# A change to a kernel

A Trainium2 kernel in raw Bass. Each change is traced through the code before it is run; then its result is given, and at the end why.

## The inputs

From the reference program:

~~~python
kernel_name = 'mk_dlrm_tower_d1_rec_r8_52bc2c'
~~~

The reference program's inputs, by name, type and shape:

~~~text
dense_ctx: float32 [2048, 16]
ids: int32 [2048, 32]
tbl_0: float32 [1250, 64]
tbl_1: float32 [1000, 64]
tbl_2: float32 [125000, 64]
tbl_3: float32 [1000, 64]
tbl_4: float32 [125000, 64]
tbl_5: float32 [1250, 64]
tbl_6: float32 [12500, 64]
tbl_7: float32 [125000, 64]
tbl_8: float32 [1000, 64]
tbl_9: float32 [1250, 64]
tbl_10: float32 [1250, 64]
tbl_11: float32 [12500, 64]
tbl_12: float32 [12500, 64]
tbl_13: float32 [1000, 64]
tbl_14: float32 [1250, 64]
tbl_15: float32 [12500, 64]
tbl_16: float32 [12500, 64]
tbl_17: float32 [1000, 64]
tbl_18: float32 [1000, 64]
tbl_19: float32 [12500, 64]
tbl_20: float32 [12500, 64]
tbl_21: float32 [1000, 64]
tbl_22: float32 [12500, 64]
tbl_23: float32 [1000, 64]
tbl_24: float32 [1250, 64]
tbl_25: float32 [1000, 64]
tbl_26: float32 [1250, 64]
tbl_27: float32 [1250, 64]
tbl_28: float32 [1000, 64]
tbl_29: float32 [1250, 64]
tbl_30: float32 [1000, 64]
tbl_31: float32 [1000, 64]
W_top1: float32 [544, 512]
b_top1: float32 [512]
W_top2: float32 [512, 256]
b_top2: float32 [256]
W_top3: float32 [256, 1]
L0_rec_kernels: float32 [496, 64, 64]
~~~

## The kernel

This version passes the check below.

~~~python
from contextlib import ExitStack
import concourse.bass as bass
from concourse import mybir
ALU = mybir.AluOpType
ACT = mybir.ActivationFunctionType
F32 = mybir.dt.float32
F32R = mybir.dt.float32r
I32 = mybir.dt.int32
P = 128
FEATURES = 32
D = 64
BATCH = 2048
DENSE = 16
H1 = 512
H2 = 256
CHUNK = 512
CHUNKS = BATCH // CHUNK
TILES = CHUNK // P
ROWS = FEATURES // 2
UNITS = [(m, a) for m in range(ROWS) for a in range(m + 1)]
NU = len(UNITS)
NB = NU // 2
LEFT = FEATURES - 1
KGROUPS = sum(2 * m + 1 for m in range(ROWS))
KBLOCK = 4
KBLOCKS = KGROUPS // KBLOCK
KCOLS = KBLOCK * P
KSLOTS = 4
GSLOTS = 4
XSLOTS = 4
TSLOTS = 3
PSLOTS = 4
ZGROUPS = 64
ZBANKS = -(-2 * NU // ZGROUPS)
Z_LAST_ROWS = 2 * (2 * NU % ZGROUPS) // 4
PAIR_PAD = 32
def unit_at(m, a):
    return m * (m + 1) // 2 + a
def k_groups(u):
    m, a = UNITS[u]
    return [m * m + 2 * a] if a == m else [m * m + 2 * a, m * m + 2 * a + 1]
K_LAST_UNIT = [next(u for u in range(NU) if KBLOCK * b + KBLOCK - 1 in k_groups(u)) for b in range(KBLOCKS)]
MLP_STEPS = ("h1 first", "h1 second", "h2", "y")
MLP_AT = {0: "h1 first", 2: "h1 second", 6: "h2", 9: "y"}
def chunk_order(first):
    order = [("turn", 0)] if first else [("turn", 0), ("turn", 1)]
    for u, (m, a) in enumerate(UNITS):
        if first:
            turn = m + 1 if a == max(0, m - 3) else ROWS
        else:
            turn = m + 2 if a == 0 else ROWS
            if u in MLP_AT:
                order.append(("mlp", MLP_AT[u]))
        if turn < ROWS:
            order.append(("turn", turn))
        order.append(("unit", u))
        if u % 2 == 1 and u >= 3:
            order.append(("sum", (u - 3) // 2))
    return order + [("sum", NB - 1), ("dense", 0)]
def psum_slots(first):
    users = [e for e in chunk_order(first) if e[0] in ("unit", "mlp")]
    return {e: (n % TSLOTS, users[n - TSLOTS] if n >= TSLOTS else None) for n, e in enumerate(users)}
K_SPLIT_AT = {}
for _b in range(KSLOTS, KBLOCKS):
    K_SPLIT_AT.setdefault(K_LAST_UNIT[_b - KSLOTS] + 1, []).append(_b)
def wait(eng, sem, c, per_chunk, n):
    if isinstance(c, int) and c * per_chunk + n <= 0:
        return
    eng.wait_ge(sem, c * per_chunk + n)
def program(nc, ids, dense, tables, kg, w1, w2, columns, y):
    ctx = ExitStack()
    with ctx:
        def sb(name, shape, dt=F32):
            return ctx.enter_context(nc.sbuf_tensor(name, shape, dt))
        def sem(name):
            return ctx.enter_context(nc.semaphore(name))
        x_hi = sb("x_hi", [P, LEFT, CHUNK], F32R)
        x_lo = sb("x_lo", [P, LEFT, CHUNK], F32R)
        x_pair = sb("x_pair", [P, XSLOTS, CHUNK])
        x_rows = sb("x_rows", [P, GSLOTS, TILES, 2 * D])
        k_ring = sb("k_ring", [P, KSLOTS, KCOLS], F32R)
        product = sb("product", [P, PSLOTS, 2, CHUNK])
        w1_sb = sb("w1_sb", [P, ZBANKS, H1])
        w2_sb = sb("w2_sb", [P, H1 // P, H2])
        columns_sb = sb("columns_sb", [P, H1 // P + 2 * (H2 // P)])
        b1_sb, b2_sb, w3_sb = columns_sb[:, 0:4], columns_sb[:, 4:6], columns_sb[:, 6:8]
        z_sb = sb("z_sb", [P, ZBANKS, CHUNK])
        h1_sb = sb("h1_sb", [P, H1 // P, CHUNK])
        h2_sb = sb("h2_sb", [P, H2 // P, CHUNK])
        ident = sb("ident", [P, P])
        selector = sb("selector", [P, 62])
        ids_sb = sb("ids_sb", [P, FEATURES * TILES], I32)
        dense_sb = sb("dense_sb", [P, TILES, PAIR_PAD])
        k_raw = h1_sb
        y_sb = h1_sb[0:1, 0, :]
        ps_t = ctx.enter_context(nc.psum_tensor("ps_t", [P, 2 * TSLOTS, CHUNK], F32))
        ps_z = ctx.enter_context(nc.psum_tensor("ps_z", [P, CHUNK], F32))
        ps_x = ctx.enter_context(nc.psum_tensor("ps_x", [P, CHUNK], F32))
        k_store = nc.dram_tensor("k_store", (P, KGROUPS * P), F32, kind="Internal").ap()
        weights_in = sem("weights_in")
        ones_set = sem("ones_set")
        consts_set = sem("consts_set")
        selector_set = sem("selector_set")
        ids_in = sem("ids_in")
        dense_in = sem("dense_in")
        gathered = [sem(f"gathered{s}") for s in range(GSLOTS)]
        may_gather = sem("may_gather")
        turned = sem("turned")
        hi_ready = sem("hi_ready")
        lo_ready = sem("lo_ready")
        x_ready = sem("x_ready")
        pair_ready = sem("pair_ready")
        k_raw_in = [sem(f"k_raw_in{s}") for s in range(KSLOTS)]
        k_hi_ready = sem("k_hi_ready")
        k_split = sem("k_split")
        k_stored = [sem(f"k_stored{s}") for s in range(KSLOTS)]
        k_loaded = [sem(f"k_loaded{s}") for s in range(KSLOTS)]
        t_ready = sem("t_ready")
        product_ready = sem("product_ready")
        sums_done = sem("sums_done")
        dense_free = sem("dense_free")
        z_copied = sem("z_copied")
        h1_summed = sem("h1_summed")
        h1_ready = sem("h1_ready")
        h2_summed = sem("h2_summed")
        h2_ready = sem("h2_ready")
        y_summed = sem("y_summed")
        y_ready = sem("y_ready")
        y_stored = sem("y_stored")
        WEIGHTS = 3 * 16
        block = ctx.enter_context(nc.Block())
        @block.sync
        def _(sp):
            for b in range(KBLOCKS + 2):
                if b < KBLOCKS:
                    if b >= KSLOTS:
                        sp.wait_ge(k_split, b - KSLOTS + 1)
                    for half in range(2):
                        sp.dma_start(k_raw[half * D:half * D + D, b % KSLOTS, :],
                                     kg[:, b * KCOLS:(b + 1) * KCOLS]).then_inc(k_raw_in[b % KSLOTS], 16)
                if b == 1:
                    sp.dma_start(w1_sb[:], w1.rearrange("(k p) n -> p k n", p=P)).then_inc(weights_in, 16)
                    sp.dma_start(w2_sb[:], w2.rearrange("(k p) n -> p k n", p=P)).then_inc(weights_in, 16)
                    sp.dma_start(columns_sb[:], columns).then_inc(weights_in, 16)
                if b >= 2:
                    o = b - 2
                    sp.wait_ge(k_split, o + 1)
                    sp.dma_start(k_store[:, o * KCOLS:(o + 1) * KCOLS],
                                 k_ring[:, o % KSLOTS, :].bitcast(F32)).then_inc(k_stored[o % KSLOTS], 16)
            for s in range(KSLOTS):
                sp.wait_ge(k_stored[s], 16 * (KBLOCKS // KSLOTS))
            with sp.Fori(1, CHUNKS) as c:
                for b in range(KBLOCKS):
                    if b < KSLOTS:
                        wait(sp, t_ready, c - 1, NU, K_LAST_UNIT[KBLOCKS + b - KSLOTS] + 1)
                    else:
                        wait(sp, t_ready, c, NU, K_LAST_UNIT[b - KSLOTS] + 1)
                    sp.dma_start(k_ring[:, b % KSLOTS, :].bitcast(F32),
                                 k_store[:, b * KCOLS:(b + 1) * KCOLS]).then_inc(k_loaded[b % KSLOTS], 16)
        @block.gpsimd
        def _(pool):
            nc.gpsimd.memset(ident[:], 1.0).then_inc(ones_set, 1)
            pool.wait_ge(ones_set, 1)
            nc.gpsimd.affine_select(out=ident[:], in_=ident[:], compare_op=ALU.is_equal, fill=0.0, base=0,
                                    pattern=[[-1, P]], channel_multiplier=1).then_inc(consts_set, 1)
            pool.wait_ge(consts_set, 1)
            with pool.Fori(0, CHUNKS) as c:
                pool.dma_start(ids_sb[:], ids[bass.ds(c * P, P), :]).then_inc(ids_in, 16)
                pool.wait_ge(ids_in, c * 16 + 16)
                pool.sem_inc(may_gather, 1)
                for m in range(ROWS):
                    if m >= GSLOTS:
                        pool.wait_ge(turned, c * ROWS + m - GSLOTS + 1)
                        pool.sem_inc(may_gather, 1)
                    for f in (2 * m, 2 * m + 1):
                        for t in range(TILES):
                            n = f * TILES + t
                            at = (f % 2) * D
                            nc.gpsimd.indirect_dma_start(
                                x_rows[:, m % GSLOTS, t, at:at + D], None, tables[f],
                                bass.IndirectOffsetOnAxis(ap=ids_sb[:, n:n + 1], axis=0),
                            ).then_inc(gathered[m % GSLOTS], 16)
                pool.wait_ge(dense_free, c + 1)
                pool.dma_start(dense_sb[:, :, Z_LAST_ROWS:Z_LAST_ROWS + DENSE],
                               dense[bass.ds(c * P, P), :].rearrange("p (t k) -> p t k", k=DENSE),
                               ).then_inc(dense_in, 16)
                pool.wait_ge(turned, c * ROWS + ROWS)
        def chunk_tensor(pe, c, first):
            slots = psum_slots(first)
            def turn(m):
                uses = ROWS // GSLOTS
                wait(pe, gathered[m % GSLOTS], c, 32 * TILES * uses, 32 * TILES * (m // GSLOTS + 1))
                wait(pe, pair_ready, c, ROWS, m)
                for t in range(TILES):
                    ins = pe.transpose(ps_x[:, t * P:(t + 1) * P], x_rows[:, m % GSLOTS, t, :], ident[:])
                ins.then_inc(turned, 1)
            def slot_free(user):
                slot, before = slots[user]
                if before is None:
                    wait(pe, product_ready, c, NU, 0)
                elif before[0] == "unit":
                    wait(pe, product_ready, c, NU, before[1] + 1)
                elif before[1] == "h1 first":
                    wait(pe, h1_ready, c, H1 // P, 2 - H1 // P)
                elif before[1] == "h1 second":
                    wait(pe, h1_ready, c, H1 // P, 0)
                elif before[1] == "h2":
                    wait(pe, h2_ready, c, H2 // P, 0)
                else:
                    wait(pe, y_ready, c, 1, 0)
                return slot
            def stage1(u):
                m, a = UNITS[u]
                slot = slot_free(("unit", u))
                if a == m:
                    wait(pe, x_ready, c, LEFT, 2 * m + 1)
                elif a == m - 1:
                    wait(pe, x_ready, c, LEFT, 2 * m)
                for g, k in enumerate(k_groups(u)):
                    b, at = divmod(k, KBLOCK)
                    if at == 0:
                        if first:
                            pe.wait_ge(k_split, b + 1)
                        else:
                            wait(pe, k_loaded[b % KSLOTS], c - 1, 16 * (KBLOCKS // KSLOTS),
                                 16 * (b // KSLOTS + 1))
                    weights = k_ring[:, b % KSLOTS, at * P:(at + 1) * P]
                    bank = ps_t[:, 2 * slot + g, :]
                    pe.matmul(bank, weights, x_hi[:, 2 * a + g, :], start=True, stop=False)
                    ins = pe.matmul(bank, weights, x_lo[:, 2 * a + g, :], start=False, stop=True)
                ins.then_inc(t_ready, 1)
            def stage2(n):
                wait(pe, product_ready, c, NU, 2 * n + 2)
                bank, at = divmod(4 * n, ZGROUPS)
                if at == 0:
                    wait(pe, z_copied, c, ZBANKS, bank)
                pair = at // 4
                for k in range(4):
                    u, g = 2 * n + k // 2, k % 2
                    m, a = UNITS[u]
                    moving = x_pair[:, m % XSLOTS, :] if a == m and g == 1 else product[:, u % PSLOTS, g, :]
                    ins = pe.matmul(ps_z[32 * k:32 * k + 32, :], selector[:, 30 - 2 * pair:62 - 2 * pair],
                                    moving, start=(pair == 0),
                                    stop=(pair == ZGROUPS // 4 - 1 or (n == NB - 1 and k > 0)))
                ins.then_inc(sums_done, 1)
            def add_dense():
                wait(pe, dense_in, c, 16, 16)
                for t in range(TILES):
                    ins = pe.matmul(ps_z[0:32, t * P:(t + 1) * P], dense_sb[:, t, :], ident[:],
                                    start=False, stop=(t == TILES - 1))
                ins.then_inc(dense_free, 1)
            for what, n in chunk_order(first):
                if what == "turn":
                    turn(n)
                elif what == "unit":
                    stage1(n)
                elif what == "sum":
                    stage2(n)
                elif what == "mlp":
                    mlp_tensor(pe, c - 1, n, slot_free((what, n)))
                else:
                    add_dense()
        def mlp_tensor(pe, c, step, slot):
            if step in ("h1 first", "h1 second"):
                for bank in range(2):
                    n = bank + 2 * (step == "h1 second")
                    for k in range(ZBANKS):
                        if n == 0:
                            wait(pe, z_copied, c, ZBANKS, k + 1)
                        ins = pe.matmul(ps_t[:, 2 * slot + bank, :], w1_sb[:, k, n * P:(n + 1) * P],
                                        z_sb[:, k, :], start=(k == 0), stop=(k == ZBANKS - 1))
                    ins.then_inc(h1_summed, 1)
            elif step == "h2":
                for n in range(H2 // P):
                    for k in range(H1 // P):
                        if n == 0:
                            wait(pe, h1_ready, c, H1 // P, k + 1)
                        ins = pe.matmul(ps_t[:, 2 * slot + n, :], w2_sb[:, k, n * P:(n + 1) * P],
                                        h1_sb[:, k, :], start=(k == 0), stop=(k == H1 // P - 1))
                    ins.then_inc(h2_summed, 1)
            else:
                for k in range(H2 // P):
                    wait(pe, h2_ready, c, H2 // P, k + 1)
                    ins = pe.matmul(ps_t[0:1, 2 * slot, :], w3_sb[:, k:k + 1], h2_sb[:, k, :],
                                    start=(k == 0), stop=(k == H2 // P - 1))
                ins.then_inc(y_summed, 1)
        @block.tensor
        def _(pe):
            pe.wait_ge(consts_set, 1)
            pe.wait_ge(selector_set, 3)
            chunk_tensor(pe, 0, True)
            pe.wait_ge(weights_in, WEIGHTS)
            with pe.Fori(1, CHUNKS) as c:
                chunk_tensor(pe, c, False)
            pe.wait_ge(product_ready, CHUNKS * NU)
            for slot, step in enumerate(MLP_STEPS):
                if slot >= TSLOTS:
                    pe.wait_ge(h1_ready, CHUNKS * (H1 // P))
                mlp_tensor(pe, CHUNKS - 1, step, slot % TSLOTS)
        def chunk_vector(dve, c, first):
            slots = psum_slots(first)
            def split_x(m):
                for f in range(2 * m, min(2 * m + 2, LEFT)):
                    lanes = slice((f % 2) * D, (f % 2) * D + D)
                    wait(dve, hi_ready, c, LEFT, f + 1)
                    dve.tensor_tensor(x_lo[lanes, f, :], x_pair[lanes, m % XSLOTS, :], x_hi[lanes, f, :],
                                      ALU.subtract).then_inc(lo_ready, 1)
            def split_k(b):
                dve.wait_ge(k_hi_ready, b + 1)
                dve.tensor_tensor(k_ring[D:P, b % KSLOTS, :], k_raw[D:P, b % KSLOTS, :],
                                  k_ring[D:P, b % KSLOTS, :], ALU.subtract).then_inc(k_split, 1)
            def multiply(u):
                m, a = UNITS[u]
                wait(dve, t_ready, c, NU, u + 1)
                if a == 0:
                    wait(dve, pair_ready, c, ROWS, m + 1)
                if u >= PSLOTS:
                    wait(dve, sums_done, c, NB, (u - PSLOTS) // 2 + 1)
                elif u == 0 and not first:
                    wait(dve, sums_done, c, NB, 0)
                slot = 2 * slots[("unit", u)][0]
                right = x_pair[:, m % XSLOTS, :]
                if a == m:
                    ins = dve.tensor_tensor(product[:, u % PSLOTS, 0, :], ps_t[:, slot, :], right, ALU.mult)
                else:
                    ins = dve.tensor_tensor(product[:, u % PSLOTS, :, :], ps_t[:, slot:slot + 2, :],
                                            x_pair[:, m % XSLOTS:m % XSLOTS + 1, :].to_broadcast([P, 2, CHUNK]),
                                            ALU.mult)
                ins.then_inc(product_ready, 1)
            if first:
                for b in range(KSLOTS):
                    split_k(b)
            turned_pairs = []
            for what, n in chunk_order(first):
                if what == "unit":
                    while turned_pairs and turned_pairs[0] <= UNITS[n][0]:
                        split_x(turned_pairs.pop(0))
                    multiply(n)
                if what in ("unit", "mlp"):
                    while turned_pairs:
                        split_x(turned_pairs.pop(0))
                if what == "turn":
                    turned_pairs.append(n)
                elif what == "unit" and first:
                    for b in K_SPLIT_AT.get(n, []):
                        split_k(b)
        @block.vector
        def _(dve):
            dve.memset(selector[:], 0.0).then_inc(selector_set, 1)
            dve.memset(dense_sb[:], 0.0).then_inc(dense_free, 1)
            dve.wait_ge(selector_set, 1)
            dve.memset(selector[0:D, 30:31], 1.0).then_inc(selector_set, 1)
            dve.memset(selector[D:P, 31:32], 1.0).then_inc(selector_set, 1)
            chunk_vector(dve, 0, True)
            with dve.Fori(1, CHUNKS) as c:
                chunk_vector(dve, c, False)
        def chunk_scalar(act, c, first):
            slots = psum_slots(first)
            def copy_x(m):
                wait(act, turned, c, ROWS, m + 1)
                if m >= XSLOTS:
                    last = unit_at(m - XSLOTS, m - XSLOTS)
                    wait(act, product_ready, c, NU, last + 1)
                    wait(act, sums_done, c, NB, last // 2 + 1)
                elif m == 0 and not first:
                    wait(act, product_ready, c, NU, 0)
                    wait(act, sums_done, c, NB, 0)
                pair = x_pair[:, m % XSLOTS, :]
                act.copy(pair, ps_x[:]).then_inc(pair_ready, 1)
                wait(act, pair_ready, c, ROWS, m + 1)
                features = range(2 * m, min(2 * m + 2, LEFT))
                own = [slice((f % 2) * D, (f % 2) * D + D) for f in features]
                other = [slice((1 - f % 2) * D, (1 - f % 2) * D + D) for f in features]
                for f, lanes in zip(features, own):
                    act.copy(x_hi[lanes, f, :], pair[lanes, :]).then_inc(hi_ready, 1)
                for f, lanes, far in zip(features, own, other):
                    act.copy(x_hi[far, f, :], pair[lanes, :])
                for f, lanes, far in zip(features, own, other):
                    wait(act, lo_ready, c, LEFT, f + 1)
                    act.copy(x_lo[far, f, :], x_lo[lanes, f, :]).then_inc(x_ready, 1)
            def round_k(b):
                wait(act, k_raw_in[b % KSLOTS], 0, 0, 32 * (b // KSLOTS + 1))
                if b >= KSLOTS:
                    act.wait_ge(t_ready, K_LAST_UNIT[b - KSLOTS] + 1)
                    act.wait_ge(k_stored[b % KSLOTS], 16 * (b // KSLOTS))
                act.copy(k_ring[:, b % KSLOTS, :], k_raw[:, b % KSLOTS, :]).then_inc(k_hi_ready, 1)
            def copy_z(k):
                if k < ZBANKS - 1:
                    wait(act, sums_done, c, NB, (k + 1) * ZGROUPS // 4)
                else:
                    wait(act, dense_free, c, 1, 2)
                act.copy(z_sb[:, k, :], ps_z[:]).then_inc(z_copied, 1)
            if first:
                for b in range(KSLOTS):
                    round_k(b)
            for what, n in chunk_order(first):
                if what == "turn":
                    copy_x(n)
                elif what == "unit" and first:
                    for b in K_SPLIT_AT.get(n, []):
                        round_k(b)
                elif what == "sum" and (n + 1) % (ZGROUPS // 4) == 0:
                    copy_z((n + 1) // (ZGROUPS // 4) - 1)
                elif what == "mlp":
                    mlp_scalar(act, c - 1, n, slots[(what, n)][0])
                elif what == "dense":
                    copy_z(ZBANKS - 1)
                    if not first:
                        wait(act, y_stored, c, 16, 0)
        def mlp_scalar(act, c, step, slot):
            if step in ("h1 first", "h1 second"):
                for bank in range(2):
                    n = bank + 2 * (step == "h1 second")
                    wait(act, h1_summed, c, H1 // P, n + 1)
                    act.activation(h1_sb[:, n, :], ps_t[:, 2 * slot + bank, :], ACT.Relu,
                                   bias=b1_sb[:, n:n + 1]).then_inc(h1_ready, 1)
            elif step == "h2":
                for n in range(H2 // P):
                    wait(act, h2_summed, c, H2 // P, n + 1)
                    act.activation(h2_sb[:, n, :], ps_t[:, 2 * slot + n, :], ACT.Relu,
                                   bias=b2_sb[:, n:n + 1]).then_inc(h2_ready, 1)
            else:
                wait(act, y_summed, c, 1, 1)
                act.copy(y_sb, ps_t[0:1, 2 * slot, :]).then_inc(y_ready, 1)
                wait(act, y_ready, c, 1, 1)
                act.dma_start(y[:, bass.ds(c * CHUNK, CHUNK)], y_sb).then_inc(y_stored, 16)
        @block.scalar
        def _(act):
            chunk_scalar(act, 0, True)
            act.wait_ge(weights_in, WEIGHTS)
            with act.Fori(1, CHUNKS) as c:
                chunk_scalar(act, c, False)
            for slot, step in enumerate(MLP_STEPS):
                mlp_scalar(act, CHUNKS - 1, step, slot % TSLOTS)
            act.wait_ge(y_stored, 16 * CHUNKS)
def pair_index(i, j):
    return i * (FEATURES - 1) - i * (i - 1) // 2 + j - i - 1
def kernel(**inputs):
    import numpy as np
    import concourse.bacc as bacc
    from concourse.bass_utils import run_bass_kernel_spmd
    k = np.asarray(inputs["L0_rec_kernels"])
    kg = np.zeros((D, KGROUPS, 2, D), k.dtype)
    w1 = np.asarray(inputs["W_top1"])
    w1_rows = np.zeros((ZBANKS * P, H1), w1.dtype)
    for u, (m, a) in enumerate(UNITS):
        for g in range(2):
            n = 2 * u + g
            row = (n // ZGROUPS) * P + (n % 4) * 32 + 2 * ((n % ZGROUPS) // 4)
            for half in range(2):
                i, j = 2 * a + g, 2 * m + half
                if a == m and g == 1:
                    w1_rows[row + half] = w1[j]
                elif i < j:
                    kg[:, k_groups(u)[g], half] = k[pair_index(i, j)]
                    w1_rows[row + half] = w1[FEATURES + pair_index(i, j)]
    dense_row = (ZBANKS - 1) * P + Z_LAST_ROWS
    w1_rows[dense_row:dense_row + DENSE] = w1[-DENSE:]
    ids = np.asarray(inputs["ids"]).reshape(CHUNKS, TILES, P, FEATURES).transpose(0, 2, 3, 1)
    dense = np.asarray(inputs["dense_ctx"]).reshape(CHUNKS, TILES, P, DENSE).transpose(0, 2, 1, 3)
    columns = np.concatenate([np.asarray(inputs[n]).reshape(-1, P) for n in ("b_top1", "b_top2", "W_top3")]).T
    arrays = {
        "ids": np.ascontiguousarray(ids).reshape(CHUNKS * P, FEATURES * TILES),
        "dense": np.ascontiguousarray(dense).reshape(CHUNKS * P, TILES * DENSE),
        "kg": kg.reshape(D, KGROUPS * P),
        "w1": w1_rows,
        "w2": np.asarray(inputs["W_top2"]),
        "columns": np.ascontiguousarray(columns),
    }
    for f in range(FEATURES):
        arrays[f"tbl_{f}"] = np.asarray(inputs[f"tbl_{f}"])
    nc = bacc.Bacc("TRN2", target_bir_lowering=False, num_devices=1)
    ap = {n: nc.dram_tensor(n, v.shape, mybir.dt.from_np(v.dtype), kind="ExternalInput").ap()
          for n, v in arrays.items()}
    y = nc.dram_tensor("y", (1, BATCH), F32, kind="ExternalOutput").ap()
    program(nc, ap["ids"], ap["dense"], [ap[f"tbl_{f}"] for f in range(FEATURES)], ap["kg"],
            ap["w1"], ap["w2"], ap["columns"], y)
    result = run_bass_kernel_spmd(nc, [arrays], core_ids=[0])
    return result.results[0]["y"].reshape(BATCH, 1)
~~~

## The check

Each version is built for the chip and then run in the instruction-level simulator with its race detector on. The run must end, and the outputs must be finite and agree with the reference within bounds. A version can fail by a data race, a semaphore race, a deadlock, NaN or inf, wrong values, a read of memory that it has not written, or a refusal by the build. The simulator fills memory that was never written with NaN and refuses most reads of bytes that still belong to an earlier tile.

## Change 1, to the kernel above

~~~diff
--- before.py
+++ after.py
@@ -63,6 +63,13 @@
 K_SPLIT_AT = {}
 for _b in range(KSLOTS, KBLOCKS):
     K_SPLIT_AT.setdefault(K_LAST_UNIT[_b - KSLOTS] + 1, []).append(_b)
+K_BY_POOL = tuple(b for b in range(24, 60) if b % 2)
+def wait_k_split(eng, k_split, k_split_by_pool, b):
+    by_pool = sum(other <= b for other in K_BY_POOL)
+    if b in K_BY_POOL:
+        eng.wait_ge(k_split_by_pool, by_pool)
+    else:
+        eng.wait_ge(k_split, b + 1 - by_pool)
 def wait(eng, sem, c, per_chunk, n):
     if isinstance(c, int) and c * per_chunk + n <= 0:
         return
@@ -113,6 +120,7 @@
         k_raw_in = [sem(f"k_raw_in{s}") for s in range(KSLOTS)]
         k_hi_ready = sem("k_hi_ready")
         k_split = sem("k_split")
+        k_split_by_pool = sem("k_split_by_pool")
         k_stored = [sem(f"k_stored{s}") for s in range(KSLOTS)]
         k_loaded = [sem(f"k_loaded{s}") for s in range(KSLOTS)]
         t_ready = sem("t_ready")
@@ -134,7 +142,7 @@
             for b in range(KBLOCKS + 2):
                 if b < KBLOCKS:
                     if b >= KSLOTS:
-                        sp.wait_ge(k_split, b - KSLOTS + 1)
+                        wait_k_split(sp, k_split, k_split_by_pool, b - KSLOTS)
                     for half in range(2):
                         sp.dma_start(k_raw[half * D:half * D + D, b % KSLOTS, :],
                                      kg[:, b * KCOLS:(b + 1) * KCOLS]).then_inc(k_raw_in[b % KSLOTS], 16)
@@ -144,7 +152,7 @@
                     sp.dma_start(columns_sb[:], columns).then_inc(weights_in, 16)
                 if b >= 2:
                     o = b - 2
-                    sp.wait_ge(k_split, o + 1)
+                    wait_k_split(sp, k_split, k_split_by_pool, o)
                     sp.dma_start(k_store[:, o * KCOLS:(o + 1) * KCOLS],
                                  k_ring[:, o % KSLOTS, :].bitcast(F32)).then_inc(k_stored[o % KSLOTS], 16)
             for s in range(KSLOTS):
@@ -157,6 +165,44 @@
                         wait(sp, t_ready, c, NU, K_LAST_UNIT[b - KSLOTS] + 1)
                     sp.dma_start(k_ring[:, b % KSLOTS, :].bitcast(F32),
                                  k_store[:, b * KCOLS:(b + 1) * KCOLS]).then_inc(k_loaded[b % KSLOTS], 16)
+        def chunk_pool(pool, c, first):
+            def gather(m):
+                if m >= GSLOTS:
+                    wait(pool, turned, c, ROWS, m - GSLOTS + 1)
+                pool.sem_inc(may_gather, 1)
+                for f in (2 * m, 2 * m + 1):
+                    for t in range(TILES):
+                        n = f * TILES + t
+                        at = (f % 2) * D
+                        nc.gpsimd.indirect_dma_start(
+                            x_rows[:, m % GSLOTS, t, at:at + D], None, tables[f],
+                            bass.IndirectOffsetOnAxis(ap=ids_sb[:, n:n + 1], axis=0),
+                        ).then_inc(gathered[m % GSLOTS], 16)
+            pool.dma_start(ids_sb[:], ids[bass.ds(c * P, P), :]).then_inc(ids_in, 16)
+            wait(pool, ids_in, c, 16, 16)
+            for m in range(GSLOTS):
+                gather(m)
+            splits = 0
+            for what, n in chunk_order(first):
+                if what == "turn" and n + GSLOTS < ROWS:
+                    if splits:
+                        pool.wait_ge(k_split_by_pool, splits)
+                    gather(n + GSLOTS)
+                    m = n + GSLOTS
+                elif what == "unit" and first:
+                    for b in K_SPLIT_AT.get(n, []):
+                        if b in K_BY_POOL:
+                            pool.wait_ge(gathered[m % GSLOTS], 32 * TILES * (m // GSLOTS + 1))
+                            pool.wait_ge(k_hi_ready, b + 1)
+                            splits += 1
+                            nc.gpsimd.tensor_tensor(k_ring[D:P, b % KSLOTS, :], k_raw[D:P, b % KSLOTS, :],
+                                                    k_ring[D:P, b % KSLOTS, :], ALU.subtract,
+                                                    ).then_inc(k_split_by_pool, 1)
+            wait(pool, dense_free, c, 1, 1)
+            pool.dma_start(dense_sb[:, :, Z_LAST_ROWS:Z_LAST_ROWS + DENSE],
+                           dense[bass.ds(c * P, P), :].rearrange("p (t k) -> p t k", k=DENSE),
+                           ).then_inc(dense_in, 16)
+            wait(pool, turned, c, ROWS, ROWS)
         @block.gpsimd
         def _(pool):
             nc.gpsimd.memset(ident[:], 1.0).then_inc(ones_set, 1)
@@ -164,27 +210,9 @@
             nc.gpsimd.affine_select(out=ident[:], in_=ident[:], compare_op=ALU.is_equal, fill=0.0, base=0,
                                     pattern=[[-1, P]], channel_multiplier=1).then_inc(consts_set, 1)
             pool.wait_ge(consts_set, 1)
-            with pool.Fori(0, CHUNKS) as c:
-                pool.dma_start(ids_sb[:], ids[bass.ds(c * P, P), :]).then_inc(ids_in, 16)
-                pool.wait_ge(ids_in, c * 16 + 16)
-                pool.sem_inc(may_gather, 1)
-                for m in range(ROWS):
-                    if m >= GSLOTS:
-                        pool.wait_ge(turned, c * ROWS + m - GSLOTS + 1)
-                        pool.sem_inc(may_gather, 1)
-                    for f in (2 * m, 2 * m + 1):
-                        for t in range(TILES):
-                            n = f * TILES + t
-                            at = (f % 2) * D
-                            nc.gpsimd.indirect_dma_start(
-                                x_rows[:, m % GSLOTS, t, at:at + D], None, tables[f],
-                                bass.IndirectOffsetOnAxis(ap=ids_sb[:, n:n + 1], axis=0),
-                            ).then_inc(gathered[m % GSLOTS], 16)
-                pool.wait_ge(dense_free, c + 1)
-                pool.dma_start(dense_sb[:, :, Z_LAST_ROWS:Z_LAST_ROWS + DENSE],
-                               dense[bass.ds(c * P, P), :].rearrange("p (t k) -> p t k", k=DENSE),
-                               ).then_inc(dense_in, 16)
-                pool.wait_ge(turned, c * ROWS + ROWS)
+            chunk_pool(pool, 0, True)
+            with pool.Fori(1, CHUNKS) as c:
+                chunk_pool(pool, c, False)
         def chunk_tensor(pe, c, first):
             slots = psum_slots(first)
             def turn(m):
@@ -220,7 +248,7 @@
                     b, at = divmod(k, KBLOCK)
                     if at == 0:
                         if first:
-                            pe.wait_ge(k_split, b + 1)
+                            wait_k_split(pe, k_split, k_split_by_pool, b)
                         else:
                             wait(pe, k_loaded[b % KSLOTS], c - 1, 16 * (KBLOCKS // KSLOTS),
                                  16 * (b // KSLOTS + 1))
@@ -343,7 +371,8 @@
                     turned_pairs.append(n)
                 elif what == "unit" and first:
                     for b in K_SPLIT_AT.get(n, []):
-                        split_k(b)
+                        if b not in K_BY_POOL:
+                            split_k(b)
         @block.vector
         def _(dve):
             dve.memset(selector[:], 0.0).then_inc(selector_set, 1)
~~~

### Trace

1. Hunks in order.
 - `K_BY_POOL`: odd blocks 25, 27, ..., 59 (18 blocks), plus a wait helper that picks one of two semaphores.
 - New semaphore `k_split_by_pool`.
 - Two SP waits, for `k_raw` reuse and for the store of `k_ring`, use the helper.
 - `chunk_pool` replaces the Pool loop. It touches `ids_sb`, `x_rows`, `gathered`, `turned`, `may_gather`, `dense_sb`, `k_raw`, `k_ring`, `k_hi_ready`.
 - The Pool body runs chunk 0 apart and then `Fori(1, CHUNKS)`.
 - PE's first-chunk weight wait uses the helper.
 - DVE skips the Pool blocks.

2. Are the helper's counts right? KGROUPS is 256, so there are 64 blocks. For b=24, `by_pool` is 0 and the wait is k_split >= 25; DVE has then split 0..24. For b=25 the wait is k_split_by_pool >= 1. For b=26 it is 26+1-1 = 26, and DVE's blocks up to 26 are 0..24 and 26, which are 26. For b=59 it is Pool count 18. For b=63 it is 64-18 = 46, the whole DVE total. DVE splits in rising b because K_LAST_UNIT rises and no two blocks share a last unit (a unit has at most 2 groups, a block 4). Each semaphore has one incrementing engine, and the Trainium skill gives DVE and each Q7 core strict FIFO order, with a Pool instruction complete only when all cores have written. A threshold therefore names one fixed set of splits.

3. A wait on block b no longer implies that b-1 is split. Does any waiter need the older meaning? SP at iteration b waits for b-4 before refilling `k_raw[:, b % 4]`, and for b-2 before storing `k_ring[:, (b-2) % 4]`. Each wait guards exactly its own slot, and SP visits every block. PE waits at `at == 0` for every b, and its weights come from slot b only. Nothing relied on the implication.

4. Pool split operands. For b=25 they are `k_ring[64:128, 1, :]`, `k_raw[64:128, 1, :]`, 64 partitions by 512, all in SBUF, so the ban on Pool touching PSUM is kept. Dtypes are float32 and float32r, as in the DVE form. `tensor_tensor` is an operation the Trainium skill's GPSIMD page describes on Pool; that page states no refusal of float32r output. Output and second input are the same bytes in the same order. Each core works on its own 16 partitions, so no core reads another's write.

5. Who wrote the inputs? `act.copy(k_ring[:, b % KSLOTS, :], k_raw...)` increments `k_hi_ready`; Pool waits b+1 = 26. ACT rounds b in order, so the 26th increment is block 25's. ACT itself waited on k_raw_in[1] >= 32*7, so the raw DMAs had landed. Both inputs are ordered.

6. Who overwrites them? Refill of raw slot 1 for b=29 is behind SP's wait for 25, Pool count 1. ACT's `round_k(29)` writes `k_ring` slot 1 after k_stored[1] >= 16*7, the store of block 25, itself behind Pool count 1, and after t_ready >= K_LAST_UNIT[25]+1. PE reads slot 1 only after count 1, and Pool had seen ACT's copy of the high half. No access is left loose.

7. `k_raw` is `h1_sb`. Could ACT's Relu writes in chunk 1 meet Pool's last read, block 59? ACT's `round_k(63)` needs k_raw_in[3] at 32*16, and SP issued that load after Pool count 18. ACT is in order, so its later writes follow. DVE's own last raw reads come before PE's weight waits, which precede `h1_summed`. Closed.

8. Pool gathers. First chunk: gathers 0..3, then at `turn n` gather n+4 for n = 0..11. `chunk_order(True)` gives turns 0, 1, ..., 15 in rising order, one each; the other order gives 0, 1, then m+2. So 16 gathers per chunk, each 8 DMAs of 16 = 128 = 32*TILES. The `turned` wait is m-3, the same value as the removed loop's. `may_gather` is incremented more often but no printed wait uses it. `ids_sb` is loaded and waited at 16c+16, and its rewrite in the next chunk follows `turned` 16c+16, when all gathers have landed since PE waited on them.

9. Is the name `m` in the split branch bound correctly? `gather(m)` has its own parameter, while the outer m is 3 after the first loop and then n+4. Block 25: block 21's last k is 87, in m=9, a=3, unit 48, so the split is at unit 49. Turn 9 came at unit 41, so outer m is 13, and the wait is gathered[1] >= 128*4 = 512, from gathers 1, 5, 9, 13, all already issued. No later gather on that slot can interfere, for Pool itself would issue it.

10. Can Pool's program order close a cycle? Pool now blocks on splits between gathers. Block 25's split waits ACT at unit 49, which needs t_ready >= 49, that is units 0..48, plus the store of 21 and load of 25. Block 25 is first used at k=100, unit 55, later than the split event. Gather 14 at turn 10 (unit 51) waits for count 1 and turned 11; PE reaches that turn without needing block 25, and needs gather 14 only at turn 14. At turn 11 (unit 62) splits is 4: blocks 25, 27, 29, 31 at units 49, 53, 57, 61. SP's load of b also follows split(b-3), whose event is earlier. Last: block 59 splits at unit 119 and is used from unit 125. Every wait points to an earlier event in one common order, or to another engine's work at the same event that does not wait back on Pool.

11. Does ACT or DVE wait back? ACT's `copy_x` waits for `lo_ready` from DVE, which comes after at most the next `multiply`, which needs PE and at most an earlier pair's `pair_ready`. DVE now skips odd blocks, which only removes waits. No loop appears.

12. Dense load: it is now issued after unit 119's split rather than after the gathers. It waits dense_free >= c+1, the same value; in chunk 0 that is the memset, and afterwards the previous `add_dense`. PE's `add_dense` is last in the order and needs nothing Pool waits on first, since turned 16 comes from turn 15. The split of 59 may still run while this DMA is issued, but their bytes are disjoint.

13. Pool and DVE share an SBUF port pair; the Trainium skill describes that as blocking, not corruption, so it costs time only. One semaphore more and no new SBUF are no concern of space.

14. Weighing: no fault was found. The riskiest new access is Pool's write of `k_ring[D:P]` beside the SP store and PE reads; `wait_k_split` with `eng.wait_ge(k_split_by_pool, by_pool)` closes it. The residual doubt is a builder rule for float32r output on Pool. The forecast is that it passes.

Verdict before the run: it passes the check (chance of passing: 82 in 100).

### Result

The version failed with a data race.

~~~text
RaceCondition: Serialization hazard (Pool instruction with Q7 core 0 reading SBUF partitions 64-79 then Pool instruction with Q7 core 4 reading SBUF partitions 64-79): the earlier instruction is Pool instruction #154 and engine Pool is only synchronized with Pool instructions through #152 when the current instruction issues; two Q7 cores both reading, or both writing, the same 16 SBUF partitions at the same time can corrupt data and hang the Pool engine (seen on trn2 hardware). Make the Pool engine wait for the earlier instruction's completion before it issues the current one.
Earlier instruction:
I-1119 :  PL TensorTensor wait:S[k_hi_ready]>=60 out=[dt.float32r@k_ring_set+132608:[[2048, 64], [1, 512]]] in=[dt.float32@h1_sb_set+132608:[[2048, 64], [1, 512]], dt.float32r@k_ring_set+132608:[[2048, 64], [1, 512]]] op=AluOpType.subtract  update:S[k_split_by_pool]++1
Current instruction:
I-1143 :  PL DMACopy out=[dt.float32@x_rows_set:[[2048, 128], [1, 64]]] in=[dt.float32@tbl_0_set:[[64, 1250], [1, 64]], dt.int32@ids_sb_set:[[128, 128], [1, 1]], R[Pool_last_index_1141]] queue=qPoolDynamic mode=Copy oob_is_err=True cce_op=AluOpType.bypass single_packet=False ant_dge_precooked=False  update:S[gathered0]+=16
~~~

## Trying a fix

The earlier line is block 59's subtract (`k_hi_ready` >= 60), the last of 18 Pool splits, at unit 119. The current line gathers from `tbl_0` into `x_rows` slot 0 (`gathered0`), the first gather of a `Fori` chunk. The split starts at partition `D` = 64, so Q7 core 0 reads 64-79; the gather reads 128 rows of `ids_sb`, where core 4 reads 64-79. The change waits for `splits` only before a gather inside `chunk_order`, and the last such gather belongs to turn 11, unit 62. Later splits have no Pool wait; turn 15, at unit 116, and `ids_in` cover none. The added `nc.gpsimd.tensor_tensor` set this off. Pool needs count 18 before leaving chunk 0. A wait straight after the event loop also covers the dense and ids loads.

~~~diff
--- before.py
+++ after.py
@@ -199,4 +199,6 @@
                                                     k_ring[D:P, b % KSLOTS, :], ALU.subtract,
                                                     ).then_inc(k_split_by_pool, 1)
+            if splits:
+                pool.wait_ge(k_split_by_pool, splits)
             wait(pool, dense_free, c, 1, 1)
             pool.dma_start(dense_sb[:, :, Z_LAST_ROWS:Z_LAST_ROWS + DENSE],
~~~

The new wait reaches 18 only when every Pool split has completed, so chunk 1's gathers can no longer meet block 59's reads. In later chunks `splits` is 0 and nothing is emitted. The wait depends only on earlier Pool instructions, whose inputs need no dense load, so it closes no cycle. No space is added. The remaining risk is a fault after this point that the early stop hid, such as in the loop's gathers, which otherwise match the old ones. Chance of passing: 90 in 100.

The patched version passed the check.

The pass confirms that waiting for the last Pool splits before chunk 1 cures the fault; the patched version was not run on a chip. The sentence before the run that `turned` at turn 15 and `ids_in` "cover none" of the later splits goes too far: PE reaches turn 15 only after its own wait for block 53, so Pool's wait for 16 turns covers the splits through block 53. Block 59's wait on `k_hi_ready` covers block 55, whose store ACT had waited for. Only the splits of blocks 57 and 59 were left unordered before the loop's gathers. The change keeps its 18 splits on Pool. It gives up the overlap of those last splits with the dense load and the next ids load, neither of which the message named. A wait just before the loop was not tried. The printed code shows no other place to mend.

## Why change 1 failed

The message gives the rule: two Q7 cores must not both read, or both write, the same 16 SBUF partitions at the same time. Before the change DVE made every split, and Pool's only computes, the memset and `affine_select`, were each waited on before any gather.

The hazard is real on trn2. Whether this program reaches it on a chip is not run: the ids DMA's latency, and its descriptors made on cores 0 and 1 after their share, probably narrow the window, but in the failing version no semaphore closes it for cores 2 and 3.

The trace in hindsight. Step 12 met the place and closed it wrongly: "The split of 59 may still run while this DMA is issued, but their bytes are disjoint." It asked only about bytes, not which cores touch which partitions, and did not carry the unfinished split on to the loop's first gather.

Step 4 took each core to work on "its own 16 partitions", a map that holds only from start 0, though the operand starts at `D`. Step 13 is right about the port pair that Pool shares with DVE, but no step asked about two Q7 cores on the same partitions.

The code showed the need: the change places `pool.wait_ge(k_split_by_pool, splits)` before gathers and `pool.wait_ge(gathered[m % GSLOTS], ...)` before splits, although their bytes differ. Step 10 even used the count of 4 at turn 11, leaving 14 splits with no such wait before `chunk_pool(pool, c, False)`. The unit and block numbers recount correctly.

To carry over. When Pool instructions have operands that start at different partitions, count the cores from the start partition of each operand of a compute, and for an indirect DMA from that of its offsets (`ids_sb` here). Where two cores would both read, or both write, the same 16 partitions, check that a semaphore wait, direct or through another engine, or an explicit drain puts the earlier instruction's completion before the later one's issue, including from the first chunk into the loop.
